# A change to a kernel

A Trainium2 kernel in raw Bass. Each change is traced through the code before it is run; then its result is given, and at the end why.

## The inputs

From the reference program:

~~~python
kernel_name = 'mk_seq_postln_d1_jaxref_r8_f4a712'
_drawn_inputs = setup_inputs
def setup_inputs(seed: int=0):
    np.random.seed(seed)
    _w = jnp.asarray
    def _L0_attn_setup():
        import jax, jax.numpy as jnp
        import numpy as np
        B, T, DM = (2, 256, 128)
        DH = 128
        NH = DM // DH
        ROTARY_BASE = 10000.0
        def fractional_rope(x, base):
            dh = x.shape[-1]
            rot, skip = jnp.split(x, 2, axis=-1)
            width = rot.shape[-1]
            half = width // 2
            t = rot.shape[-2]
            positions = jnp.arange(t)[:, None]
            dims = jnp.arange(half)
            ang_freqs = jnp.power(base, -dims / half)[None, :]
            radians = positions * ang_freqs
            cos = jnp.cos(radians).astype(x.dtype)
            sin = jnp.sin(radians).astype(x.dtype)
            even, odd = jnp.split(rot, 2, axis=-1)
            r_even = even * cos - odd * sin
            r_odd = even * sin + odd * cos
            return jnp.concatenate([r_even, r_odd, skip], axis=-1)
        key = jax.random.key(seed)
        ks = jax.random.split(key, 5)
        scale = (1.0 / DM) ** 0.5
        x = jax.random.normal(ks[0], (B, T, DM), dtype=jnp.float32)
        wq = jax.random.normal(ks[1], (NH, DM, DH), dtype=jnp.float32) * scale
        wk = jax.random.normal(ks[2], (NH, DM, DH), dtype=jnp.float32) * scale
        wv = jax.random.normal(ks[3], (NH, DM, DH), dtype=jnp.float32) * scale
        wo = jax.random.normal(ks[4], (NH * DH, DM), dtype=jnp.float32) * (1.0 / (NH * DH)) ** 0.5
        return {'x': x, 'wq': wq, 'wk': wk, 'wv': wv, 'wo': wo}
    _L0_attn_in = _L0_attn_setup()
    def _L0_ffn_setup():
        import jax, jax.numpy as jnp
        import numpy as np
        def _binarize(w):
            alpha = jax.lax.stop_gradient(jnp.mean(jnp.abs(w), axis=1, keepdims=True))
            bw = alpha * jnp.sign(w)
            return w + jax.lax.stop_gradient(bw - w)
        key = jax.random.key(seed)
        k1, k2, k3, k4, k5 = jax.random.split(key, 5)
        D, H = (128, 512)
        x = jax.random.normal(k1, (64, 196, D), dtype=jnp.float32)
        w1 = jax.random.normal(k2, (H, D), dtype=jnp.float32) * 0.02
        b1 = jax.random.normal(k3, (H,), dtype=jnp.float32) * 0.02
        w2 = jax.random.normal(k4, (D, H), dtype=jnp.float32) * 0.02
        b2 = jax.random.normal(k5, (D,), dtype=jnp.float32) * 0.02
        return {'x': x, 'w1': w1, 'b1': b1, 'w2': w2, 'b2': b2}
    _L0_ffn_in = _L0_ffn_setup()
    _d = {'L0_attn_x': _L0_attn_in['x'], 'L0_attn_wq': _L0_attn_in['wq'], 'L0_attn_wk': _L0_attn_in['wk'], 'L0_attn_wv': _L0_attn_in['wv'], 'L0_attn_wo': _L0_attn_in['wo'], 'L0_ffn_w1': _L0_ffn_in['w1'], 'L0_ffn_b1': _L0_ffn_in['b1'], 'L0_ffn_w2': _L0_ffn_in['w2'], 'L0_ffn_b2': _L0_ffn_in['b2']}
    _x0 = _d['L0_attn_x']
    _d['L0_attn_x'] = jax.random.normal(jax.random.fold_in(jax.random.key(seed), 1), (8, 1024, 128), dtype=_x0.dtype)
    del _x0
    return _d
def setup_inputs(seed=0):
    import zlib
    import numpy as np
    out = dict(_drawn_inputs(seed))
    spreads = {}
    factors = {'L0_attn_wq': 6.157, 'L0_attn_wk': 6.087, 'L0_ffn_b1': 8.0, 'L0_ffn_b2': 2.786}
    for name, (base, spread) in spreads.items():
        noise = np.random.default_rng([zlib.crc32(name.encode()), seed]).standard_normal(out[name].shape)
        drawn = base * np.exp(spread * noise) if base else spread * noise
        out[name] = jnp.asarray(drawn.astype(out[name].dtype))
    for name, factor in factors.items():
        out[name] = (out[name] * factor).astype(out[name].dtype)
    return out
~~~

## The kernel

This version passes the check below.

~~~python
import numpy as np
import concourse.bass as bass
from concourse import mybir
from contextlib import ExitStack
F32 = mybir.dt.float32
F32R = mybir.dt.float32r
BF16 = mybir.dt.bfloat16
ALU = mybir.AluOpType
ACT = mybir.ActivationFunctionType
AX = mybir.AxisListType
LN_EPS = 1e-5
MASKED = -1e30
def attention_ffn_kernel(nc, x, wq, wk, wv, wo, w1, b1, w2, b2, cos_t, sin_t, out):
    B, T, D = x.shape
    H = w1.shape[0]
    P = 128
    NT = T // P
    NF = H // P
    BANK = 512
    TG = BANK // P
    NG = NT // TG
    ROT = D // 2
    BLK = 32
    NB = P // BLK
    NP = NT // 2
    QKV = 3 * D
    ROW = [P * (r * (r + 1) // 2) for r in range(NT + 1)]
    GROUPS = (range(0, 5), range(5, NT))
    GROUP_IN = 16 * NB * NB
    LN_STEPS = 8
    ctx = ExitStack()
    with ctx:
        def sb(name, shape, dt=F32):
            return ctx.enter_context(nc.sbuf_tensor(name, shape, dt))
        def sem(name):
            return ctx.enter_context(nc.semaphore(name))
        ident = sb("ident", [P, P])
        ident_bf = sb("ident_bf", [P, P], BF16)
        mask_bf = sb("mask_bf", [P, P], BF16)
        minus_half = sb("minus_half", [P, NT])
        cos_sb = sb("cos_sb", [P, NT, 2, ROT])
        sin_sb = sb("sin_sb", [P, NT, 2, ROT])
        w_hi = sb("w_hi", [P, QKV], F32R)
        w_lo = sb("w_lo", [P, QKV], F32R)
        sgn1T = sb("sgn1T", [P, NF, P], F32R)
        sgn2T = sb("sgn2T", [P, NF, D], F32R)
        sum1 = sb("sum1", [P, NF])
        sum2 = sb("sum2", [P, 1])
        alpha1 = sb("alpha1", [P, NF])
        alpha2 = sb("alpha2", [P, 1])
        b1_sb = sb("b1_sb", [P, NF])
        b2_sb = sb("b2_sb", [P, 1])
        xq = sb("xq", [P, T])
        xT = sb("xT", [P, T])
        xT_hi = sb("xT_hi", [P, T], F32R)
        xT_lo = sb("xT_lo", [P, T], F32R)
        rot_cos = sb("rot_cos", [P, 2, 2, 2, ROT])
        rot_sin = sb("rot_sin", [P, 2, 2, 2, ROT])
        tok = [sb(f"tok{i}", [P, NT, QKV]) for i in range(2)]
        qkT_hi = sb("qkT_hi", [P, 2, T], F32R)
        qkT_lo = sb("qkT_lo", [P, 2, T], F32R)
        xa = sb("xa", [P, NT, D])
        negmax = sb("negmax", [P, NT])
        rowsum = sb("rowsum", [P, NT])
        rinv = sb("rinv", [P, NT])
        prob = [sb(f"prob{i}", [P, n * P]) for i, n in enumerate((7, 8, 6))]
        turned = sb("turned", [P, ROW[NT]])
        probT = sb("probT", [P, ROW[NT]])
        res1 = sb("res1", [P, NT, D])
        stat1 = sb("stat1", [P, NT, 6])
        ln1 = sb("ln1", [P, LN_STEPS, NT])
        x1 = [sb(f"x1_{i}", [P, NT, D]) for i in range(2)]
        x1T_hi = sb("x1T_hi", [P, T], F32R)
        x1T_lo = sb("x1T_lo", [P, T], F32R)
        hid = sb("hid", [P, NF, T])
        hid_hi = sb("hid_hi", [P, NF, T], F32R)
        hid_lo = sb("hid_lo", [P, NF, T], F32R)
        yT = sb("yT", [P, T])
        res2 = sb("res2", [P, NT, D])
        stat2 = sb("stat2", [P, NT, 6])
        ln2 = sb("ln2", [P, LN_STEPS, NT])
        y_out = sb("y_out", [P, NT, D])
        neg1 = hid[:, 0, 0:H].rearrange("p (f d) -> p f d", d=D)
        neg2 = hid[:, 0, H:2 * H]
        sgn1 = hid[:, 1, 0:H].rearrange("p (f d) -> p f d", d=D)
        sgn2 = hid[:, 1, H:2 * H]
        w1_sb = hid[:, 2, 0:H].rearrange("p (f d) -> p f d", d=D)
        wv_sb, wvT, wo_sb = (hid[:, 2, H + i * D:H + (i + 1) * D] for i in range(3))
        w2_sb = hid[:, 3, 0:H]
        w_raw = hid[:, 3, H:H + 2 * D]
        pairs = [ctx.enter_context(nc.psum_tensor(f"pair{i}", [P, 2 * BANK], F32)) for i in range(3)]
        banks = [ctx.enter_context(nc.psum_tensor(f"bank{i}", [P, BANK], F32)) for i in range(2)]
        pair_of, bank_of = {}, {}
        s_wvo_in, s_wqk_in, s_table_in, s_ffn_in = sem("s_wvo_in"), sem("s_wqk_in"), sem("s_table_in"), sem("s_ffn_in")
        s_xq_in, s_xa_in, s_stored = sem("s_xq_in"), sem("s_xa_in"), sem("s_stored")
        s_probT_in = [sem(f"s_probT_in{g}") for g in range(len(GROUPS))]
        s_const, s_prep, s_prep_pe, s_sums = sem("s_const"), sem("s_prep"), sem("s_prep_pe"), sem("s_sums")
        s_wqk, s_wvo, s_weights = sem("s_wqk"), sem("s_wvo"), sem("s_weights")
        def sems(name, n):
            return [sem(f"{name}{i}") for i in range(n)]
        s_qkv, s_qkT, s_score, s_px = sems("s_qkv", NP), sems("s_qkT", 4), sems("s_score", NT), sems("s_px", NT)
        s_x1T, s_up, s_down, s_yTok = sems("s_x1T", NG), sems("s_up", NF), sems("s_down", NG), sems("s_yTok", NG)
        s_xT_hi, s_tok, s_qkT_hi, s_exp = sems("s_xT_hi", NG), sems("s_tok", NP), sems("s_qkT_hi", 4), sems("s_exp", NT)
        s_x1T_hi, s_gelu, s_hid_hi, s_yT = sems("s_x1T_hi", NG), sems("s_gelu", NF), sems("s_hid_hi", NF), sems("s_yT", NG)
        s_xT, s_rot_mul, s_qkT_lo, s_max, s_turned = (
            sems("s_xT", NG), sems("s_rot_mul", NP), sems("s_qkT_lo", 4), sems("s_max", NT), sems("s_turned", NT))
        s_rinv, s_res1, s_stat1, s_x1, s_x1T_lo = (
            sems("s_rinv", NG), sems("s_res1", NT), sems("s_stat1", NG), sems("s_x1", NG), sems("s_x1T_lo", NG))
        s_res2, s_stat2 = sems("s_res2", NG), sem("s_stat2")
        s_xT_lo, s_rot_add, s_hid_lo, s_ln1, s_ln2, s_y = (
            sems("s_xT_lo", NG), sems("s_rot_add", NP), sems("s_hid_lo", NF), sems("s_ln1", NG), sem("s_ln2"), sem("s_y"))
        def half(h):
            return slice(h * BANK, (h + 1) * BANK)
        def tiles(h):
            return range(TG * h, TG * (h + 1))
        def live(c):
            return 0 <= c < B
        block = ctx.enter_context(nc.Block())
        @block.sync
        def _(sp):
            sp.dma_start(wv_sb, wv[0]).then_inc(s_wvo_in, 16)
            sp.dma_start(wo_sb, wo).then_inc(s_wvo_in, 16)
            sp.dma_start(w_raw[:, 0:D], wq[0]).then_inc(s_wqk_in, 16)
            sp.dma_start(w_raw[:, D:2 * D], wk[0]).then_inc(s_wqk_in, 16)
            sp.dma_start(cos_sb[:, :, :, :], cos_t).then_inc(s_table_in, 16)
            sp.dma_start(sin_sb[:, :, :, :], sin_t).then_inc(s_table_in, 16)
            sp.dma_start(w1_sb, w1.rearrange("(p f) d -> p f d", f=NF)).then_inc(s_ffn_in, 16)
            sp.dma_start(w2_sb, w2).then_inc(s_ffn_in, 16)
            sp.dma_start(b1_sb[:, :], b1.rearrange("(p f) -> p f", f=NF)).then_inc(s_ffn_in, 16)
            sp.dma_start(b2_sb[:, :], b2.rearrange("(p a) -> p a", a=1)).then_inc(s_ffn_in, 16)
            def stripes(c):
                sp.wait_ge(s_xT[0], c)
                sp.wait_ge(s_xT[1], c)
                for n in range(NB):
                    sp.dma_start(xq[n * BLK:(n + 1) * BLK, :].rearrange("j (m i) -> j m i", i=BLK),
                                 x[c].rearrange("(m j) d -> j m d", j=BLK)[:, :, n * BLK:(n + 1) * BLK]
                                 ).then_inc(s_xq_in, 16)
            def tokens(c):
                if c > 0:
                    sp.wait_ge(s_res1[NT - 1], c)
                sp.dma_start(xa[:, :, :], x[c].rearrange("(n p) d -> p n d", p=P)).then_inc(s_xa_in, 16)
            def carry(g, c):
                rows = GROUPS[g]
                sp.wait_ge(s_turned[rows[-1]], c + 1)
                if c > 0:
                    sp.wait_ge(s_px[rows[-1]], c)
                span = slice(ROW[rows[0]], ROW[rows[-1] + 1])
                for n in range(NB):
                    squares = turned[n * BLK:(n + 1) * BLK, span].rearrange("i (m c j) -> i m c j", c=NB, j=BLK)
                    for k in range(NB):
                        keys = probT[k * BLK:(k + 1) * BLK, span].rearrange("i (m n j) -> i m n j", n=NB, j=BLK)
                        sp.dma_start(keys[:, :, n, :], squares[:, :, k, :]).then_inc(s_probT_in[g], 16)
            def store(c):
                sp.wait_ge(s_y, c + 1)
                sp.dma_start(out[c].rearrange("(n p) d -> p n d", p=P), y_out[:, :, :]).then_inc(s_stored, 16)
            def step(b):
                if live(b - 3):
                    carry(0, b - 3)
                    carry(1, b - 3)
                if live(b - 6):
                    store(b - 6)
                if 0 < b < B:
                    stripes(b)
                if live(b - 2):
                    tokens(b - 2)
            for b in range(B + 6):
                step(b)
            sp.wait_ge(s_stored, 16 * B)
        @block.gpsimd
        def _(pool):
            pool.memset(ident[:, :], 0.0).then_inc(s_const, 1)
            pool.memset(ident_bf[:, :], 0.0).then_inc(s_const, 1)
            pool.memset(mask_bf[:, :], 0.0).then_inc(s_const, 1)
            pool.memset(minus_half[:, :], -0.5).then_inc(s_const, 1)
            pool.wait_ge(s_const, 4)
            for m in (ident, ident_bf):
                pool.affine_select(out=m[:, :], in_=m[:, :], compare_op=ALU.not_equal, fill=1.0,
                                   base=0, pattern=[[-1, P]], channel_multiplier=1).then_inc(s_const, 1)
            pool.affine_select(out=mask_bf[:, :], in_=mask_bf[:, :], compare_op=ALU.is_ge, fill=MASKED,
                               base=0, pattern=[[-1, P]], channel_multiplier=1).then_inc(s_const, 1)
            def norm_factors(stat, ln, ts, done, before):
                def after(n):
                    pool.wait_ge(done, LN_STEPS * before + n)
                mean_e, m2_e, mean_o, m2_o = (stat[:, ts, j] for j in (1, 2, 4, 5))
                total, diff, mean, semi, m2, part, square, rstd = (ln[:, j, ts] for j in range(8))
                pool.tensor_tensor(total, mean_e, mean_o, ALU.add).then_inc(done, 1)
                pool.tensor_tensor(diff, mean_e, mean_o, ALU.subtract).then_inc(done, 1)
                pool.tensor_tensor(m2, m2_e, m2_o, ALU.add).then_inc(done, 1)
                after(2)
                pool.tensor_scalar(ln[:, 2:4, ts], ln[:, 0:2, ts], 0.5, None, ALU.mult).then_inc(done, 1)
                after(3)
                pool.tensor_scalar(part, m2, 1.0 / D, LN_EPS, ALU.mult, ALU.add).then_inc(done, 1)
                after(4)
                pool.tensor_tensor(square, semi, semi, ALU.mult).then_inc(done, 1)
                after(6)
                pool.tensor_tensor(part, part, square, ALU.add).then_inc(done, 1)
                after(7)
                pool.tensor_tensor(rstd, part, minus_half[:, ts], ALU.pow).then_inc(done, 1)
            def xT_low(h, c):
                pool.wait_ge(s_xT_hi[h], c + 1)
                pool.tensor_tensor(xT_lo[:, half(h)], xT[:, half(h)], xT_hi[:, half(h)].bitcast(F32),
                                   ALU.subtract).then_inc(s_xT_lo[h], 1)
            def rotation_sum(i, c):
                pool.wait_ge(s_tok[i], c + 1)
                two = tok[c % 2][:, 2 * i:2 * i + 2, 0:2 * D].rearrange("p n (j d) -> p n j d", d=D)
                pool.tensor_tensor(two[:, :, :, 0:ROT], rot_cos[:, i % 2, :, :, :], rot_sin[:, i % 2, :, :, :],
                                   ALU.add).then_inc(s_rot_add[i], 1)
            def first_factors(h, c):
                pool.wait_ge(s_stat1[h], c + 1)
                norm_factors(stat1, ln1, slice(TG * h, TG * (h + 1)), s_ln1[h], c)
            def second_factors(c):
                pool.wait_ge(s_stat2, c + 1)
                norm_factors(stat2, ln2, slice(0, NT), s_ln2, c)
            def second_norm(h, c):
                if h == 0:
                    pool.wait_ge(s_ln2, LN_STEPS * (c + 1))
                    if c > 0:
                        pool.wait_ge(s_stored, 16 * c)
                for t in tiles(h):
                    ins = pool.tensor_scalar(y_out[:, t, :], res2[:, t, :], ln2[:, 2, t:t + 1], ln2[:, 7, t:t + 1],
                                             ALU.subtract, ALU.mult)
                if h == NG - 1:
                    ins.then_inc(s_y, 1)
            def hidden_low(j, c):
                pool.wait_ge(s_hid_hi[j], c + 1)
                pool.tensor_tensor(hid_lo[:, j, :], hid[:, j, :], hid_hi[:, j, :].bitcast(F32),
                                   ALU.subtract).then_inc(s_hid_lo[j], 1)
            def step(b):
                if live(b - 4):
                    hidden_low(3, b - 4)
                if live(b - 1):
                    xT_low(1, b - 1)
                if live(b - 3):
                    first_factors(1, b - 3)
                if live(b - 5):
                    second_factors(b - 5)
                    second_norm(0, b - 5)
                    second_norm(1, b - 5)
                if live(b - 1):
                    rotation_sum(0, b - 1)
                    rotation_sum(1, b - 1)
                    rotation_sum(2, b - 1)
                if live(b - 3):
                    hidden_low(0, b - 3)
                if live(b - 1):
                    rotation_sum(3, b - 1)
                if live(b - 3):
                    hidden_low(1, b - 3)
                if live(b - 2):
                    first_factors(0, b - 2)
                if live(b):
                    xT_low(0, b)
                if live(b - 3):
                    hidden_low(2, b - 3)
            for b in range(B + 5):
                step(b)
        @block.tensor
        def _(pe):
            pe.wait_ge(s_const, 7)
            def setup_turn_wv():
                pe.wait_ge(s_wvo_in, 32)
                pe.transpose(banks[1][:, 0:P], wv_sb, ident[:, :]).then_inc(s_prep_pe, 1)
            def setup_wvo():
                pe.wait_ge(s_prep, 1)
                pe.matmul(banks[0][:, 0:D], wvT, wo_sb, start=True, stop=True).then_inc(s_prep_pe, 1)
            def wait_freed(task, i, c):
                if task == "score":
                    pe.wait_ge(s_exp[i], c + 1)
                if task == "qkv":
                    pe.wait_ge(s_tok[i], c + 1)
                if task == "up":
                    pe.wait_ge(s_gelu[i], c + 1)
                if task == "px":
                    pe.wait_ge(s_res1[i], c + 1)
                if task == "down":
                    pe.wait_ge(s_yT[i], c + 1)
                if task == "qkT":
                    pe.wait_ge(s_qkT_lo[i], c + 1)
                if task == "x1T":
                    pe.wait_ge(s_x1T_lo[i], c + 1)
                if task == "sgn":
                    pe.wait_ge(s_weights, 1)
                if task == "yTok":
                    pe.wait_ge(s_res2[i], c + 1)
            def next_pair(*task):
                pair_of[task] = pairs[len(pair_of) % 3]
                if len(pair_of) > 3:
                    wait_freed(*list(pair_of)[-4])
                return pair_of[task]
            def next_bank(*task):
                bank_of[task] = banks[len(bank_of) % 2]
                if len(bank_of) > 2:
                    wait_freed(*list(bank_of)[-3])
                return bank_of[task]
            def setup_turn_sgn1():
                pe.wait_ge(s_prep, 2)
                dst = next_bank("sgn", 0, 0)
                for f in range(NF):
                    ins = pe.transpose(dst[:, f * P:(f + 1) * P], sgn1[:, f, :], ident[:, :])
                ins.then_inc(s_prep_pe, 1)
            def setup_turn_sgn2():
                pe.wait_ge(s_prep, 3)
                dst = next_bank("sgn", 1, 0)
                blocks = sgn2.rearrange("d (p f) -> d f p", f=NF)
                for f in range(NF):
                    ins = pe.transpose(dst[:, f * P:(f + 1) * P], blocks[:, f, :], ident[:, :])
                ins.then_inc(s_prep_pe, 1)
            def scores(r, c):
                for n in (0, 1) if r < TG else (2, 3):
                    pe.wait_ge(s_qkT_lo[n], c + 1)
                dst = next_pair("score", r, c)
                me = slice(r * P, (r + 1) * P)
                parts = [(qkT_hi, qkT_hi), (qkT_hi, qkT_lo), (qkT_lo, qkT_hi)]
                for lo in range(0, (r + 1) * P, BANK):
                    hi = min(lo + BANK, (r + 1) * P)
                    diagonal = hi == (r + 1) * P
                    for n, (qp, kp) in enumerate(parts):
                        ins = pe.matmul(dst[:, lo:hi], qp[:, 0, me], kp[:, 1, lo:hi],
                                        start=n == 0, stop=n == 2 and not diagonal)
                    if diagonal:
                        ins = pe.matmul(dst[:, hi - P:hi], ident_bf[:, :], mask_bf[:, :], start=False, stop=True)
                ins.then_inc(s_score[r], 1)
            def weigh(r, c):
                for g in range(len(GROUPS)):
                    if r == GROUPS[g][0]:
                        pe.wait_ge(s_probT_in[g], GROUP_IN * (c + 1))
                dst = next_bank("px", r, c)
                for j in range(r + 1):
                    keys = slice(ROW[r] + j * P, ROW[r] + (j + 1) * P)
                    ins = pe.matmul(dst[:, 0:D], probT[:, keys], tok[c % 2][:, j, 2 * D:QKV], start=j == 0, stop=j == r)
                ins.then_inc(s_px[r], 1)
            def turn_x1(h, c):
                pe.wait_ge(s_x1[h], c + 1)
                dst = next_bank("x1T", h, c)
                for t in range(TG):
                    ins = pe.transpose(dst[:, t * P:(t + 1) * P], x1[c % 2][:, TG * h + t, :], ident[:, :])
                ins.then_inc(s_x1T[h], 1)
            def up(j, c):
                if c == 0 and j == 0:
                    pe.wait_ge(s_weights, 1)
                if j == 0:
                    pe.wait_ge(s_x1T_lo[0], c + 1)
                    pe.wait_ge(s_x1T_lo[1], c + 1)
                dst = next_pair("up", j, c)
                for h in range(NG):
                    pe.matmul(dst[:, half(h)], sgn1T[:, j, :], x1T_hi[:, half(h)], start=True, stop=False)
                    ins = pe.matmul(dst[:, half(h)], sgn1T[:, j, :], x1T_lo[:, half(h)], start=False, stop=True)
                ins.then_inc(s_up[j], 1)
            def project(i, c):
                if i % 2 == 0:
                    pe.wait_ge(s_xT_lo[i // 2], c + 1)
                if c == 0 and i == 0:
                    pe.wait_ge(s_wqk, 2)
                    pe.wait_ge(s_wvo, 2)
                dst = next_pair("qkv", i, c)
                for n in range(2):
                    me = slice((2 * i + n) * P, (2 * i + n + 1) * P)
                    cols = slice(n * BANK, n * BANK + QKV)
                    pe.matmul(dst[:, cols], xT_hi[:, me], w_hi[:, :], start=True, stop=False)
                    pe.matmul(dst[:, cols], xT_hi[:, me], w_lo[:, :], start=False, stop=False)
                    ins = pe.matmul(dst[:, cols], xT_lo[:, me], w_hi[:, :], start=False, stop=True)
                ins.then_inc(s_qkv[i], 1)
            def turn_qk(n, c):
                if n % 2 == 0:
                    pe.wait_ge(s_rot_add[n], c + 1)
                    pe.wait_ge(s_rot_add[n + 1], c + 1)
                dst = next_bank("qkT", n, c)
                for t in range(TG):
                    ins = pe.transpose(dst[:, t * P:(t + 1) * P],
                                       tok[c % 2][:, TG * (n // 2) + t, (n % 2) * D:(n % 2 + 1) * D], ident[:, :])
                ins.then_inc(s_qkT[n], 1)
            def down(h, c):
                dst = next_bank("down", h, c)
                for j in range(NF):
                    pe.wait_ge(s_hid_lo[j], c + 1)
                    pe.matmul(dst[:, :], sgn2T[:, j, :], hid_hi[:, j, half(h)], start=j == 0, stop=False)
                    ins = pe.matmul(dst[:, :], sgn2T[:, j, :], hid_lo[:, j, half(h)], start=False, stop=j == NF - 1)
                ins.then_inc(s_down[h], 1)
            def turn_y(h, c):
                pe.wait_ge(s_yT[h], c + 1)
                dst = next_bank("yTok", h, c)
                for t in range(TG):
                    me = slice((TG * h + t) * P, (TG * h + t + 1) * P)
                    ins = pe.transpose(dst[:, t * P:(t + 1) * P], yT[:, me], ident[:, :])
                ins.then_inc(s_yTok[h], 1)
            setup_turn_wv()
            setup_wvo()
            def step(b):
                if live(b - 1):
                    project(1, b - 1)
                if live(b - 4):
                    down(1, b - 4)
                if live(b - 3):
                    up(0, b - 3)
                if live(b - 4):
                    turn_y(0, b - 4)
                    turn_y(1, b - 4)
                if live(b - 1):
                    project(2, b - 1)
                    project(3, b - 1)
                if live(b - 2):
                    weigh(0, b - 2)
                if live(b - 1):
                    turn_qk(0, b - 1)
                if live(b - 3):
                    up(1, b - 3)
                    up(2, b - 3)
                if live(b - 2):
                    weigh(1, b - 2)
                    weigh(2, b - 2)
                if live(b - 1):
                    turn_qk(1, b - 1)
                if live(b - 3):
                    up(3, b - 3)
                if live(b - 2):
                    weigh(3, b - 2)
                if live(b - 1):
                    turn_qk(2, b - 1)
                    scores(0, b - 1)
                if live(b - 2):
                    weigh(4, b - 2)
                if live(b - 1):
                    scores(1, b - 1)
                    turn_qk(3, b - 1)
                    scores(2, b - 1)
                if live(b - 2):
                    weigh(5, b - 2)
                    weigh(6, b - 2)
                if live(b - 1):
                    scores(3, b - 1)
                    scores(4, b - 1)
                if live(b - 2):
                    turn_x1(0, b - 2)
                    weigh(7, b - 2)
                if live(b - 1):
                    scores(5, b - 1)
                if live(b):
                    project(0, b)
                if live(b - 1):
                    scores(6, b - 1)
                if live(b - 3):
                    down(0, b - 3)
                if live(b - 1):
                    scores(7, b - 1)
                if b - 1 == 0:
                    setup_turn_sgn1()
                    setup_turn_sgn2()
                if live(b - 2):
                    turn_x1(1, b - 2)
            for b in range(B + 4):
                step(b)
        @block.scalar
        def _(act):
            for n in range(NB):
                act.dma_start(xq[n * BLK:(n + 1) * BLK, :].rearrange("j (m i) -> j m i", i=BLK),
                              x[0].rearrange("(m j) d -> j m d", j=BLK)[:, :, n * BLK:(n + 1) * BLK]
                              ).then_inc(s_xq_in, 16)
            def exponentials(r, c):
                act.wait_ge(s_max[r], c + 1)
                if r >= 3:
                    act.wait_ge(s_turned[r - 3], c + 1)
                elif c > 0:
                    act.wait_ge(s_turned[(6, 7, 5)[r]], c)
                act.activation(prob[r % 3][:, 0:(r + 1) * P], pair_of["score", r, c][:, 0:(r + 1) * P], ACT.Exp,
                               bias=negmax[:, r:r + 1], accum_out=rowsum[:, r:r + 1]).then_inc(s_exp[r], 1)
            def xT_high(h, c):
                act.wait_ge(s_xT[h], c + 1)
                if c > 0:
                    act.wait_ge(s_qkv[2 * h + 1], c)
                act.activation(xT_hi[:, half(h)], xT[:, half(h)], ACT.Copy).then_inc(s_xT_hi[h], 1)
            def tok_copy(i, c):
                act.wait_ge(s_rot_mul[i], c + 1)
                if c > 1:
                    act.wait_ge(s_px[NT - 1], c - 1)
                two = pair_of["qkv", i, c][:, :].rearrange("p (n c) -> p n c", c=BANK)
                act.activation(tok[c % 2][:, 2 * i:2 * i + 2, :], two[:, :, 0:QKV], ACT.Copy).then_inc(s_tok[i], 1)
            def qkT_high(n, c):
                act.wait_ge(s_qkT[n], c + 1)
                act.activation(qkT_hi[:, n % 2, half(n // 2)], bank_of["qkT", n, c][:, :], ACT.Copy).then_inc(s_qkT_hi[n], 1)
            def x1T_high(h, c):
                act.wait_ge(s_x1T[h], c + 1)
                act.activation(x1T_hi[:, half(h)], bank_of["x1T", h, c][:, :], ACT.Copy).then_inc(s_x1T_hi[h], 1)
            def gelu(j, c):
                act.wait_ge(s_up[j], c + 1)
                if c > 0:
                    act.wait_ge(s_hid_lo[j], c)
                act.activation(hid[:, j, :], pair_of["up", j, c][:, :], ACT.Gelu, bias=b1_sb[:, j:j + 1],
                               scale=alpha1[:, j:j + 1]).then_inc(s_gelu[j], 1)
            def hidden_high(j, c):
                act.wait_ge(s_gelu[j], c + 1)
                if c > 0:
                    act.wait_ge(s_down[NG - 1], c)
                act.activation(hid_hi[:, j, :], hid[:, j, :], ACT.Copy).then_inc(s_hid_hi[j], 1)
            def y_half(h, c):
                act.wait_ge(s_down[h], c + 1)
                if c > 0:
                    act.wait_ge(s_yTok[h], c)
                act.activation(yT[:, half(h)], bank_of["down", h, c][:, :], ACT.Identity, bias=b2_sb[:, 0:1],
                               scale=alpha2[:, 0:1]).then_inc(s_yT[h], 1)
            def step(b):
                if live(b - 2):
                    exponentials(5, b - 2)
                if live(b - 1):
                    tok_copy(0, b - 1)
                if live(b - 4):
                    y_half(0, b - 4)
                if live(b - 2):
                    exponentials(6, b - 2)
                if live(b - 3):
                    x1T_high(1, b - 3)
                if live(b - 2):
                    exponentials(7, b - 2)
                if live(b - 4):
                    y_half(1, b - 4)
                if live(b - 1):
                    tok_copy(1, b - 1)
                if live(b - 3):
                    gelu(0, b - 3)
                if live(b - 1):
                    tok_copy(2, b - 1)
                    qkT_high(0, b - 1)
                if live(b - 3):
                    hidden_high(0, b - 3)
                if live(b - 1):
                    tok_copy(3, b - 1)
                if live(b - 3):
                    gelu(1, b - 3)
                if live(b - 1):
                    qkT_high(1, b - 1)
                if live(b - 3):
                    hidden_high(1, b - 3)
                    gelu(2, b - 3)
                if live(b - 1):
                    qkT_high(2, b - 1)
                if live(b - 3):
                    gelu(3, b - 3)
                if live(b):
                    xT_high(0, b)
                if live(b - 1):
                    qkT_high(3, b - 1)
                    exponentials(0, b - 1)
                if live(b - 3):
                    hidden_high(2, b - 3)
                if live(b - 1):
                    exponentials(1, b - 1)
                if live(b - 3):
                    hidden_high(3, b - 3)
                if live(b - 1):
                    exponentials(2, b - 1)
                    exponentials(3, b - 1)
                    exponentials(4, b - 1)
                if live(b):
                    xT_high(1, b)
                if live(b - 2):
                    x1T_high(0, b - 2)
            for b in range(B + 4):
                step(b)
        @block.vector
        def _(dve):
            def setup_wvT():
                dve.wait_ge(s_prep_pe, 1)
                dve.tensor_copy(wvT, banks[1][:, 0:P]).then_inc(s_prep, 1)
            def setup_wqk():
                q_part = w_raw[:, 0:D]
                dve.wait_ge(s_wqk_in, 32)
                dve.tensor_scalar(q_part, q_part, 1.0 / D, None, ALU.mult).then_inc(s_sums, 1)
                dve.wait_ge(s_sums, 1)
                dve.tensor_copy(w_hi[:, 0:2 * D], w_raw).then_inc(s_wqk, 1)
                dve.wait_ge(s_wqk, 1)
                dve.tensor_tensor(w_lo[:, 0:2 * D], w_raw, w_hi[:, 0:2 * D].bitcast(F32),
                                  ALU.subtract).then_inc(s_wqk, 1)
            def setup_wvo():
                dve.wait_ge(s_prep_pe, 2)
                dve.tensor_copy(w_hi[:, 2 * D:QKV], banks[0][:, 0:D]).then_inc(s_wvo, 1)
                dve.wait_ge(s_wvo, 1)
                dve.tensor_tensor(w_lo[:, 2 * D:QKV], banks[0][:, 0:D], w_hi[:, 2 * D:QKV].bitcast(F32),
                                  ALU.subtract).then_inc(s_wvo, 1)
            def setup_signs():
                dve.wait_ge(s_ffn_in, 16 * 4)
                dve.tensor_scalar(neg1, w1_sb, 0.0, None, ALU.is_lt).then_inc(s_sums, 1)
                dve.tensor_scalar(neg2, w2_sb, 0.0, None, ALU.is_lt).then_inc(s_sums, 1)
                dve.wait_ge(s_sums, 3)
                dve.scalar_tensor_tensor(sgn1, w1_sb, 0.0, neg1, ALU.is_gt, ALU.subtract).then_inc(s_prep, 1)
                dve.scalar_tensor_tensor(sgn2, w2_sb, 0.0, neg2, ALU.is_gt, ALU.subtract).then_inc(s_prep, 1)
            def setup_magnitudes():
                dve.tensor_reduce(sum1[:, :], w1_sb, axis=AX.X, op=ALU.add,
                                  apply_absolute_value=True).then_inc(s_sums, 1)
                dve.tensor_reduce(sum2[:, :], w2_sb, axis=AX.X, op=ALU.add,
                                  apply_absolute_value=True).then_inc(s_sums, 1)
            def setup_weights():
                dve.wait_ge(s_prep_pe, 3)
                dve.tensor_copy(sgn1T[:, :, :].rearrange("p f m -> p (f m)"), bank_of["sgn", 0, 0][:, :])
                dve.wait_ge(s_sums, 5)
                dve.tensor_scalar(alpha1[:, :], sum1[:, :], 1.0 / D, None, ALU.mult)
                dve.tensor_scalar(alpha2[:, :], sum2[:, :], 1.0 / H, None, ALU.mult)
                dve.wait_ge(s_prep_pe, 4)
                dve.tensor_copy(sgn2T[:, :, :].rearrange("p f m -> p (f m)"), bank_of["sgn", 1, 0][:, :]).then_inc(s_weights, 1)
            def row_max(r, c):
                dve.wait_ge(s_score[r], c + 1)
                dve.tensor_reduce(negmax[:, r:r + 1], pair_of["score", r, c][:, 0:(r + 1) * P], axis=AX.X, op=ALU.max,
                                  negate=True).then_inc(s_max[r], 1)
            def turn_row(r, c):
                dve.wait_ge(s_exp[r], c + 1)
                for g in range(len(GROUPS)):
                    if c > 0 and r == GROUPS[g][0]:
                        dve.wait_ge(s_probT_in[g], GROUP_IN * c)
                dve.transpose(turned[:, ROW[r]:ROW[r + 1]], prob[r % 3][:, 0:(r + 1) * P]).then_inc(s_turned[r], 1)
            def reciprocals(h, c):
                rows = slice(TG * h, TG * (h + 1))
                dve.wait_ge(s_exp[TG * h + TG - 1], c + 1)
                if c > 0:
                    dve.wait_ge(s_res1[TG * h + TG - 1], c)
                dve.reciprocal(rinv[:, rows], rowsum[:, rows]).then_inc(s_rinv[h], 1)
            def residual1(r, c):
                if r == 0:
                    dve.wait_ge(s_xa_in, 16 * (c + 1))
                if r % TG == 0:
                    dve.wait_ge(s_rinv[r // TG], c + 1)
                    if c > 0:
                        dve.wait_ge(s_x1[r // TG], c)
                dve.wait_ge(s_px[r], c + 1)
                dve.scalar_tensor_tensor(res1[:, r, :], bank_of["px", r, c][:, 0:D], rinv[:, r:r + 1], xa[:, r, :],
                                         ALU.mult, ALU.add).then_inc(s_res1[r], 1)
            def statistics1(r, c):
                dve.wait_ge(s_res1[r], c + 1)
                ins = dve.bn_stats(stat1[:, r, :], res1[:, r, :])
                if r % TG == TG - 1:
                    ins.then_inc(s_stat1[r // TG], 1)
            def first_norm(h, c):
                dve.wait_ge(s_ln1[h], LN_STEPS * (c + 1))
                if c > 1:
                    dve.wait_ge(s_res2[h], c - 1)
                for t in tiles(h):
                    ins = dve.tensor_scalar(x1[c % 2][:, t, :], res1[:, t, :], ln1[:, 2, t:t + 1], ln1[:, 7, t:t + 1],
                                            ALU.subtract, ALU.mult)
                ins.then_inc(s_x1[h], 1)
            def x1T_low(h, c):
                dve.wait_ge(s_x1T_hi[h], c + 1)
                dve.tensor_tensor(x1T_lo[:, half(h)], bank_of["x1T", h, c][:, :], x1T_hi[:, half(h)].bitcast(F32),
                                  ALU.subtract).then_inc(s_x1T_lo[h], 1)
            def residual2(h, c):
                dve.wait_ge(s_yTok[h], c + 1)
                if h == 0 and c > 0:
                    dve.wait_ge(s_y, c)
                dve.tensor_tensor(res2[:, TG * h:TG * (h + 1), :],
                                  bank_of["yTok", h, c][:, :].rearrange("p (n d) -> p n d", d=D),
                                  x1[c % 2][:, TG * h:TG * (h + 1), :], ALU.add).then_inc(s_res2[h], 1)
            def statistics2(h, c):
                dve.wait_ge(s_res2[h], c + 1)
                for t in tiles(h):
                    ins = dve.bn_stats(stat2[:, t, :], res2[:, t, :])
                if h == NG - 1:
                    ins.then_inc(s_stat2, 1)
            def x_squares(h, c):
                if h == 0:
                    dve.wait_ge(s_xq_in, 16 * NB * (c + 1))
                if c > 0:
                    dve.wait_ge(s_xT_lo[h], c)
                dve.transpose(xT[:, half(h)], xq[:, half(h)]).then_inc(s_xT[h], 1)
            def rotate(i, c):
                if c == 0 and i == 0:
                    dve.wait_ge(s_table_in, 32)
                dve.wait_ge(s_qkv[i], c + 1)
                if i >= 2:
                    dve.wait_ge(s_rot_add[i - 2], c + 1)
                elif c > 0:
                    dve.wait_ge(s_rot_add[i + 2], c)
                rows = slice(2 * i, 2 * i + 2)
                two = pair_of["qkv", i, c][:, :].rearrange("p (n c) -> p n c", c=BANK)
                turning = two[:, :, 0:2 * D].rearrange("p n (j d) -> p n j d", d=D)[:, :, :, 0:ROT]
                dve.tensor_tensor(rot_cos[:, i % 2, :, :, :], turning, cos_sb[:, rows, :, :], ALU.mult)
                dve.tensor_tensor(rot_sin[:, i % 2, :, :, 0:BLK], turning[:, :, :, BLK:ROT], sin_sb[:, rows, :, 0:BLK],
                                  ALU.mult)
                dve.tensor_tensor(rot_sin[:, i % 2, :, :, BLK:ROT], turning[:, :, :, 0:BLK], sin_sb[:, rows, :, BLK:ROT],
                                  ALU.mult).then_inc(s_rot_mul[i], 1)
            def qkT_low(n, c):
                dve.wait_ge(s_qkT_hi[n], c + 1)
                dve.tensor_tensor(qkT_lo[:, n % 2, half(n // 2)], bank_of["qkT", n, c][:, :],
                                  qkT_hi[:, n % 2, half(n // 2)].bitcast(F32), ALU.subtract).then_inc(s_qkT_lo[n], 1)
            setup_wvT()
            setup_wqk()
            setup_wvo()
            def step(b):
                if live(b - 2):
                    turn_row(3, b - 2)
                if live(b - 3):
                    residual1(7, b - 3)
                if live(b - 2):
                    turn_row(4, b - 2)
                if live(b - 3):
                    statistics1(7, b - 3)
                    x1T_low(0, b - 3)
                if live(b - 2):
                    row_max(5, b - 2)
                if live(b - 1):
                    rotate(0, b - 1)
                if live(b - 2):
                    row_max(6, b - 2)
                if live(b - 3):
                    first_norm(1, b - 3)
                if live(b - 2):
                    turn_row(5, b - 2)
                if b - 2 == 0:
                    setup_magnitudes()
                    setup_weights()
                if live(b - 2):
                    row_max(7, b - 2)
                if live(b - 3):
                    x1T_low(1, b - 3)
                if live(b - 1):
                    rotate(1, b - 1)
                if live(b - 2):
                    turn_row(6, b - 2)
                    turn_row(7, b - 2)
                    reciprocals(0, b - 2)
                if live(b - 4):
                    residual2(0, b - 4)
                    residual2(1, b - 4)
                if live(b - 1):
                    rotate(2, b - 1)
                if live(b):
                    x_squares(0, b)
                if live(b - 2):
                    residual1(0, b - 2)
                if live(b - 1):
                    rotate(3, b - 1)
                    qkT_low(0, b - 1)
                if live(b - 2):
                    statistics1(0, b - 2)
                if live(b):
                    x_squares(1, b)
                if live(b - 2):
                    residual1(1, b - 2)
                    residual1(2, b - 2)
                if live(b - 4):
                    statistics2(0, b - 4)
                if live(b - 1):
                    qkT_low(1, b - 1)
                if live(b - 4):
                    statistics2(1, b - 4)
                if live(b - 2):
                    residual1(3, b - 2)
                    statistics1(1, b - 2)
                if b - 1 == 0:
                    setup_signs()
                if live(b - 2):
                    statistics1(2, b - 2)
                    reciprocals(1, b - 2)
                if live(b - 1):
                    row_max(0, b - 1)
                if live(b - 2):
                    statistics1(3, b - 2)
                if live(b - 1):
                    qkT_low(2, b - 1)
                if live(b - 2):
                    residual1(4, b - 2)
                if live(b - 1):
                    row_max(1, b - 1)
                    qkT_low(3, b - 1)
                if live(b - 2):
                    statistics1(4, b - 2)
                    first_norm(0, b - 2)
                if live(b - 1):
                    row_max(2, b - 1)
                if live(b - 2):
                    residual1(5, b - 2)
                    residual1(6, b - 2)
                if live(b - 1):
                    turn_row(0, b - 1)
                    row_max(3, b - 1)
                    turn_row(1, b - 1)
                    row_max(4, b - 1)
                    turn_row(2, b - 1)
                if live(b - 2):
                    statistics1(5, b - 2)
                    statistics1(6, b - 2)
            for b in range(B + 4):
                step(b)
def rotation_tables(T, D, base=10000.0):
    P = 128
    half = D // 4
    freqs = np.power(np.float32(base), -np.arange(half, dtype=np.float32) / np.float32(half), dtype=np.float32)
    radians = np.arange(T, dtype=np.float32)[:, None] * freqs[None, :]
    cos, sin = np.cos(radians), np.sin(radians)
    tables = []
    for halves in ((cos, cos), (-sin, sin)):
        rows = np.concatenate(halves, axis=1).reshape(T // P, P, 1, 2 * half)
        tables.append(np.ascontiguousarray(np.broadcast_to(rows, (T // P, P, 2, 2 * half)).transpose(1, 0, 2, 3)))
    return tables
_INS = ['L0_attn_x', 'L0_attn_wq', 'L0_attn_wk', 'L0_attn_wv', 'L0_attn_wo',
        'L0_ffn_w1', 'L0_ffn_b1', 'L0_ffn_w2', 'L0_ffn_b2']
def kernel(**inputs):
    import concourse.bacc as _bacc
    from concourse.bass_utils import run_bass_kernel_spmd as _run
    nc = _bacc.Bacc("TRN2", target_bir_lowering=False, num_devices=1)
    given = {name: np.ascontiguousarray(inputs[name]) for name in _INS}
    given["cos"], given["sin"] = rotation_tables(given['L0_attn_x'].shape[1], given['L0_attn_x'].shape[2])
    arrays, args = {}, []
    for name, a in given.items():
        arrays[f"in_{name}_dram"] = a
        args.append(nc.dram_tensor(f"in_{name}_dram", a.shape, mybir.dt.from_np(a.dtype), kind="ExternalInput").ap())
    shape = given['L0_attn_x'].shape
    args.append(nc.dram_tensor("out_0_dram", shape, F32, kind="ExternalOutput").ap())
    attention_ffn_kernel(nc, *args)
    r = _run(nc, [arrays], core_ids=[0])
    return r.results[0]["out_0_dram"]
~~~

## The check

Each version is built for the chip and then run in the instruction-level simulator with its race detector on. The run must end, and the outputs must be finite and agree with the reference within bounds. A version can fail by a data race, a semaphore race, a deadlock, NaN or inf, wrong values, a read of memory that it has not written, or a refusal by the build. The simulator fills memory that was never written with NaN and refuses most reads of bytes that still belong to an earlier tile. The race detector takes semaphore waits and drains, with what follows from them, as order. Queue order serves between TensorE's matmuls and transposes, except in the row-tile case below; on another engine it does not order a compute instruction's write after an earlier compute instruction's read, whatever the distance. It also counts as data races, when nothing orders them, two engines on one PSUM bank and 32-partition quadrant, reads included; two matmuls from different row tiles of one tiling mode into one bank and quadrant; and two Pool instructions in which different Q7 cores both read or both write the same 16 partitions, the cores being counted from each operand's start partition. A wait on an engine's compute instruction covers its earlier compute instructions. Most reads of SBUF or PSUM bytes last written under another tensor's name are refused, padding included.

## Change 1, to the kernel above

~~~diff
--- before.py
+++ after.py
@@ -467,7 +467,7 @@
                 act.wait_ge(s_xT[h], c + 1)
                 if c > 0:
                     act.wait_ge(s_qkv[2 * h + 1], c)
-                act.activation(xT_hi[:, half(h)], xT[:, half(h)], ACT.Copy).then_inc(s_xT_hi[h], 1)
+                act.activation(xT_hi[:, half(h)], xT[:, half(h)], ACT.Identity, bias=ln1[:, 2, 0:1], scale=ln1[:, 7, 0:1]).then_inc(s_xT_hi[h], 1)
             def tok_copy(i, c):
                 act.wait_ge(s_rot_mul[i], c + 1)
                 if c > 1:
~~~

### Trace

1. The diff has one hunk. In `xT_high`, `act.activation(xT_hi..., xT..., ACT.Copy)` becomes `ACT.Identity, bias=ln1[:, 2, 0:1], scale=ln1[:, 7, 0:1]`. The output slice `xT_hi[:, half(h)]`, the input slice `xT[:, half(h)]`, the two existing waits and the increment of `s_xT_hi[h]` stay. Two reads of `ln1` are added on the scalar engine. No PSUM bank is touched.

2. Are the new operands legal? `ln1 = sb("ln1", [P, LN_STEPS, NT])` is [128, 8, 8] float32. `ln1[:, 2, 0:1]` is [128, 1] at element 16 of the row, and `ln1[:, 7, 0:1]` is [128, 1] at element 56. Both are in bounds. The Trainium skill (ScalarE: Activation LUTs) says that an ACTIVATE takes scale and bias as immediates or per-partition pointers and computes func(scale * in + bias). `y_half` already uses Identity with both as pointers. The form builds.

3. Who writes those bytes, and when? The only writer of `ln1` is `norm_factors(stat1, ln1, slice(TG * h, TG * (h + 1)), s_ln1[h], c)` on Pool. Column 0 belongs to h = 0. Index 2 is `mean`, written by `pool.tensor_scalar(ln[:, 2:4, ts], ...)`, the fourth instruction. Index 7 is `rstd`, written by the eighth. There is no memset of `ln1`; the start-up memsets cover `ident`, `ident_bf`, `mask_bf` and `minus_half` only.

4. First trip. The scalar queue at b = 0 has `live(b)` true and issues `xT_high(0, 0)`. It waits for `s_xT[0]` at 1, which comes from `x_squares(0, 0)` on the vector engine at b = 0. With c = 0 the second wait is skipped. Then the activation reads both `ln1` columns.

5. Could Pool have written them by then? `first_factors(0, 0)` is in Pool's b = 2 step and waits for `s_stat1[0]` at 1. That comes from `statistics1(3, 0)`, which waits for `s_res1[3]`, hence `s_px[3]` from `weigh(3, 0)`. That needs `probT`, the turned exponentials, the scores, `qkT`, `tok` and `s_qkv`. `project(0, 0)` waits for `s_xT_lo[0]`, and `xT_low(0, 0)` waits for `s_xT_hi[0]`, which this very activation increments. The writer therefore depends on the reader, so on every schedule the first read comes before any write of `ln1`.

6. Could the bytes hold something by another route? `ln1` has its own allocation for the whole kernel; no view such as those over `hid` aliases it. The bytes were never written, and the simulator fills such bytes with NaN. If the read were let through, `xT_hi` would be NaN in all 512 columns of the half, and so would the projections.

7. The second half, `xT_high(1, 0)`, is issued at the end of step b = 0 with the same operands. `project(1, 0)` needs `s_xT_lo[1]` only through `project(2, 0)`, but the scores and factors of batch 0 need both halves, so this read is also before the first write.

8. Middle trip. `xT_high(0, 2)` waits for `s_xT[0]` at 3 and `s_qkv[1]` at 2. The write `first_factors(0, 0)` has increments on `s_ln1[0]`, whose printed waits are on Pool and in `first_norm` on the vector engine. At the scalar step b = 2 nothing waits for `s_ln1[0]`, nor does Pool wait for that activation before writing. A race on `ln1` column 0 is open there. It lies much later than the first read.

9. Last trips. `xT_high(1, 7)` at b = 7 would scale x by the factors of an older batch, mean as bias and rstd as scale. Even with finite bytes the values would be less exact, since `xT_hi` would no longer be a rounding of `xT`. `xT_low` would store `xT - xT_hi` as the remainder, and the omitted low-by-low term would no longer be as small. No semaphore count moves, so there is no deadlock or semaphore race.

10. Ranking: the read of unwritten `ln1` at `xT_high(0, 0)` is certain and is the earliest; NaN is its consequence, and the race and less exact values come later. The forecast is a failure on reading memory that was never written.

Verdict before the run: it reads memory that it has not written, or goes out of bounds (chance of passing: 1 in 100).

### Result

The version read memory that it had not written, or went out of bounds.

~~~text
RuntimeError: Attempt to read data for sbuf tensor ln1 (id: 43) accessed memory that's uninitialized
~~~

## Why change 1 failed

Another version passed the same check. Against the failing version:

~~~diff
--- before.py
+++ after.py
@@ -467,7 +467,7 @@
                 act.wait_ge(s_xT[h], c + 1)
                 if c > 0:
                     act.wait_ge(s_qkv[2 * h + 1], c)
-                act.activation(xT_hi[:, half(h)], xT[:, half(h)], ACT.Identity, bias=ln1[:, 2, 0:1], scale=ln1[:, 7, 0:1]).then_inc(s_xT_hi[h], 1)
+                act.activation(xT_hi[:, half(h)], xT[:, half(h)], ACT.Copy).then_inc(s_xT_hi[h], 1)
             def tok_copy(i, c):
                 act.wait_ge(s_rot_mul[i], c + 1)
                 if c > 1:
@@ -631,8 +631,7 @@
                 if c > 1:
                     dve.wait_ge(s_res2[h], c - 1)
                 for t in tiles(h):
-                    ins = dve.tensor_scalar(x1[c % 2][:, t, :], res1[:, t, :], ln1[:, 2, t:t + 1], ln1[:, 7, t:t + 1],
-                                            ALU.subtract, ALU.mult)
+                    ins = dve.scalar_tensor_tensor(x1[c % 2][:, t, :], res1[:, t, :], ln1[:, 2, t:t + 1], ln1[:, 7, t:t + 1].to_broadcast([P, D]), ALU.subtract, ALU.mult)
                 ins.then_inc(s_x1[h], 1)
             def x1T_low(h, c):
                 dve.wait_ge(s_x1T_hi[h], c + 1)
~~~

`xT_high` gains `bias=ln1[:, 2, 0:1], scale=ln1[:, 7, 0:1]`. In the scalar engine's step b = 0, `xT_high(0, 0)` waits only for `s_xT[0]` at 1 and then reads both columns. The only writer of `ln1` is `norm_factors` on Pool, whose first call is `first_factors(0, 0)` in step b = 2. That call needs `s_stat1[0]`, hence `s_res1[3]`, `s_px[3]`, the probabilities, the projections, `s_xT_lo[0]`, and finally the `s_xT_hi[0]` that this activation increments. The write depends on the read, so on every schedule the read comes first.

The message names tensor `ln1` and uninitialized memory. It names no instruction; `xT_high(0, 0)` is the earliest reader by the code. The deciding rule, that a read of unwritten memory fails, is the check's; the order comes from the code.

The repair restores `ACT.Copy` without the pointer operands, which removes the read and so cures the fault.

A chip would be harmed too. The Trainium skill (ScalarE: Activation LUTs) gives func(scale * in + bias), so leftover SBUF bytes would scale and shift x. Chip behaviour is not run.

The trace in hindsight. The forecast was right, for the real cause. Step 5 decided it by following the writer's dependencies back to the reader; step 3 supplied the sole writer.

Step 7 is false in "`project(1, 0)` needs `s_xT_lo[1]` only through `project(2, 0)`": `project(1, 0)` reads tiles 2 and 3, in half 0, and needs only `s_xT_lo[0]`. It is `project(2, 0)` that waits for `s_xT_lo[1]`. Its conclusion stands.

The result settles that the unwritten read is met first. The race of step 8 and the less exact values of step 9 are not run separately; the passing version has neither, since its `xT_high` no longer reads `ln1`.

To carry over. When an activation gains bias or scale pointers into a computed buffer, find that buffer's first writer and follow its waits back. If they lead to the new reader's own increment, the first read is of unwritten memory.
